# A change to a kernel

A Trainium2 kernel in Tile for eight cores. Each change is traced through the code before it is run; then its result is given, and at the end why.

## The inputs

From the reference program:

~~~python
kernel_name = 'mk_prb_d1_jaxref_r4_da2450'
~~~

The reference program's inputs, by name, type and shape, before any split over the cores:

~~~text
L0_attn_x: bfloat16 [32, 512, 256]
L0_attn_Wq: bfloat16 [256, 256]
L0_attn_bq: bfloat16 [256]
L0_attn_Wk: bfloat16 [256, 256]
L0_attn_bk: bfloat16 [256]
L0_attn_Wv: bfloat16 [256, 256]
L0_attn_bv: bfloat16 [256]
L0_attn_Wp: bfloat16 [256, 256]
L0_attn_bp: bfloat16 [256]
L0_attn_Wo: bfloat16 [256, 256]
L0_attn_bo: bfloat16 [256]
L0_attn_u: bfloat16 [1, 16, 1, 16]
L0_attn_v: bfloat16 [1, 16, 1, 16]
L0_ffn_gate_w: bfloat16 [256, 8]
L0_ffn_w1: bfloat16 [8, 256, 1024]
L0_ffn_w2: bfloat16 [8, 1024, 256]
~~~

## The kernel

This version passes the check below. Parts that the changes do not touch are left out, as marked.

~~~python
import numpy as np
import ml_dtypes
import concourse.bass as bass
from concourse import mybir
BF = mybir.dt.bfloat16
F32 = mybir.dt.float32
U16 = mybir.dt.uint16
ACTF = mybir.ActivationFunctionType
ALU = mybir.AluOpType
AX = mybir.AxisListType
NF = 44
KHI = 33
NR = 2 * NF - 1
NP = 88
EPS = 1e-5
def input_shard_spec():
    return {"L0_attn_x": (("core_a", "core_b", "hbm"), None, None)}
def _tables():
    idx = np.arange(128.0)
    w = 10000.0 ** (-2 * idx / 256)
    fr = np.concatenate([np.linspace(0, w[KHI], NF - KHI), w[:KHI]])
    mm = np.arange(512.0)
    E = np.concatenate([np.sin(mm[:, None] * w), np.cos(mm[:, None] * w)], 1)
    m = mm - 255.5
    B = np.concatenate([np.cos(m[:, None] * fr), np.sin(m[:, None] * fr[1:])], 1)
    M = np.linalg.lstsq(B, E, rcond=1e-13)[0]
    def tab(a):
        a = a[:, None] * fr
        return np.concatenate([np.cos(a), np.sin(a[:, 1:])], 1).T
    j = np.arange(512.0)
    EL = np.zeros((96, 512))
    EU = np.zeros((96, 512))
# ... lines 33 to 37 left out
    CS = np.zeros((96, 2, 512))
# ... lines 39 to 42 left out
    MX = np.zeros((256, 194))
# ... lines 44 to 48 left out
    BPI = np.zeros((1, 194))
# ... lines 50 to 52 left out
def _bf(a):
    return np.ascontiguousarray(a).astype(ml_dtypes.bfloat16)
def kernel(tc, ins, outs):
    nc = tc.nc
    PS = bass.MemoryType.PSUM
    DR = bass.MemoryType.DRAM
    out = outs[0]
    xin_d = ins["L0_attn_x"]
    EL, EU, CS, MX, BPI = _tables()
    p = np.arange(128)
    ident = np.eye(128)
    iota = np.tile(np.arange(128.0)[None], (128, 1))
# ... lines 65 to 71 left out
    for hf in range(2):
# ... lines 73 to 78 left out
    O_ID, O_IO, O_HM = 0, 128, 256
    O_BP = 4 * 194
# ... lines 81 to 83 left out
    etab_np = np.zeros((128, 4, 512))
    etab_np[0:96] = np.concatenate([EL[:, None], EU[:, None], CS], 1)
    mask_np = np.ascontiguousarray((p[:, None] > p[None, :126] + 1).astype(np.uint16))
    c16_d = nc.inline_tensor(_bf(c16_np), name="c16")
    mxc_d = nc.inline_tensor(_bf(mxc_np), name="mxc")
    c32_d = nc.inline_tensor(np.ascontiguousarray(c32_np), name="c32")
    zr_d = nc.inline_tensor(_bf(np.zeros((32, 4 * 514))), name="zrows")
    et_d = nc.inline_tensor(_bf(etab_np), name="etab")
    mk_d = nc.inline_tensor(mask_np, name="umask")
    vec, act, pool, pe, sp = nc.vector, nc.scalar, nc.gpsimd, nc.tensor, nc.sync
    with (
        tc.tile_pool(name="keep", bufs=1) as keep,
        tc.tile_pool(name="dram", bufs=1, space=DR) as dram,
    ):
        x_sb = keep.tile([128, 16, 256], BF, name="x_sb")
        for b in range(4):
            sp.dma_start(out=x_sb[:, 4 * b:4 * b + 4, :],
                         in_=xin_d[b].rearrange("(t p) d -> p t d", p=128))
        c32 = keep.tile([128, 132], F32, name="c32t")
        act.dma_start(out=c32[:], in_=c32_d[:])
        c16 = keep.tile([128, c16_np.shape[1]], BF, name="c16t")
        act.dma_start(out=c16[:], in_=c16_d[:])
        idb = c16[:, O_ID:O_ID + 128]
        iot = c16[:, O_IO:O_IO + 128]
        id32 = c32[:, 0:128]
        def wload(name, n, eng):
            t = keep.tile([128, 2, n], BF, name=name.lower() + "_w")
            eng.dma_start(out=t[:], in_=ins["L0_" + name].rearrange("(c p) n -> p c n", p=128))
            return t
        gw = wload("ffn_gate_w", 8, act)
        cols_b = keep.tile([128, 5, 2], BF, name="cols_b")
        for i, nm in enumerate(["attn_bq", "attn_bk", "attn_bv"]):
            pool.dma_start(out=cols_b[:, i, :], in_=ins["L0_" + nm].rearrange("(c p) -> p c", p=128))
        for i, nm in enumerate(["attn_u", "attn_v"]):
            pool.dma_start(out=cols_b[:, 3 + i, :],
                           in_=ins["L0_" + nm].rearrange("a h b q -> (a h b q)").rearrange("(c p) -> p c", p=128))
        wq = wload("attn_Wq", 256, sp)
        wk = wload("attn_Wk", 256, sp)
        wv = wload("attn_Wv", 256, sp)
        wp = wload("attn_Wp", 256, sp)
        wo = wload("attn_Wo", 256, sp)
        brow = keep.tile([1, 2, 256], BF, name="brow")
        sp.dma_start(out=brow[:, 0, :], in_=ins["L0_attn_bp"].rearrange("(a n) -> a n", a=1))
        sp.dma_start(out=brow[:, 1, :], in_=ins["L0_attn_bo"].rearrange("(a n) -> a n", a=1))
        umask = keep.tile([128, 126], U16, name="umask_t")
        sp.dma_start(out=umask[:], in_=mk_d[:])
        cst = keep.tile([96, 2, 512], BF, name="cst")
        sp.dma_start(out=cst[:], in_=et_d[0:96, 2:4, :])
        NG = 11
        KL = [keep.tile([128, 4, 512], BF, name=f"KL{i}") for i in range(2)]
        KU = [keep.tile([128, 4, 512], BF, name=f"KU{i}") for i in range(2)]
        GX = [keep.tile([128, 4, 514], BF, name=f"GX{i}") for i in range(NG)]
        PT = [keep.tile([128, 8 + 2048], BF, name=f"PT{i}") for i in range(3)]
        xn = keep.tile([128, 16, 256], BF, name="xn")
        qvT = keep.tile([128, 2, 2048], BF, name="qvT")
        V = keep.tile([128, 16, 16, 17], BF, name="V")
        EV = keep.tile([128, 16, 16, 17], BF, name="EV")
        E = keep.tile([128, 16, 16], BF, name="E")
        h2 = keep.tile([128, 4, 8, 256], BF, name="h2")
        pT = keep.tile([128, 4, 4, 8], F32, name="pT")
        pTb = keep.tile([128, 4, 4, 8], BF, name="pTb")
        posT = keep.tile([128, 4, 32], F32, name="posT")
        sdc = keep.tile([128, 16, 16], F32, name="sdc")
        ATz = keep.tile([128, 2, 2, 192], BF, name="ATz")
        bo_r = keep.tile([1, 256], BF, name="bo_r")
        ones = keep.tile([128, 128], BF, name="ones")
        vec.memset(ones[:], 1.0)
        qu_d = dram.tile([256, 2048], BF, name="qu_d")
        k_d = dram.tile([256, 2048], BF, name="k_d")
        pos_d = dram.tile([32, 512], BF, name="pos_d")
        y_d = [dram.tile([512, 256], BF, name=f"y_d{b}") for b in range(3)]
        r_d = [dram.tile([8, 128 * 1024], BF, name=f"r_d{b}") for b in range(3)]
        with (
            tc.tile_pool(name="pro", bufs=1) as pro,
            tc.tile_pool(name="prt", bufs=3) as prt,
            tc.tile_pool(name="pps", bufs=3, space=PS) as pps,
            tc.tile_pool(name="pps1", bufs=1, space=PS) as pps1,
        ):
            warm = pro.tile([128, 1], F32, name="warm")
            act.activation(warm[:], ones[:, 0:1], ACTF.Exp)
            mxc = pro.tile([128, mxc_np.shape[1]], BF, name="mxc_t")
            sp.dma_start(out=mxc[:], in_=mxc_d[:])
            mhalf = pro.tile([128, 16], F32, name="mhalf")
            pool.memset(mhalf[:], -0.5)
            mv = pro.tile([128, 16, 2], F32, name="mv")
            rstd = pro.tile([128, 16], F32, name="rstd")
            xT = pro.tile([128, 2, 2048], BF, name="xT")
            xnT = pro.tile([128, 2, 2048], BF, name="xnT")
            man = tc.manual_schedule(engines={mybir.EngineType.DVE, mybir.EngineType.Pool})
            man.__enter__()
            cols = pro.tile([128, 5, 2], F32, name="cols")
            pool.tensor_copy(cols[:], cols_b[:])
            bqu = pro.tile([128, 2], F32, name="bqu")
            bqv = pro.tile([128, 2], F32, name="bqv")
            pool.tensor_tensor(bqu[:], cols[:, 0, :], cols[:, 3, :], op=ALU.add)
            pool.tensor_tensor(bqv[:], cols[:, 0, :], cols[:, 4, :], op=ALU.add)
            def flip(src, dst, b):
                for d in range(2):
                    tp = pps.tile([128, 512], BF, name="tp", tag="tp", bufs=2)
                    for t in range(4):
                        pe.transpose(tp[:, t * 128:(t + 1) * 128],
                                     src[:, 4 * b + t, d * 128:(d + 1) * 128], idb)
                    act.copy(dst[:, d, b * 512:(b + 1) * 512], tp[:])
            gs = pps1.tile([128, 8], F32, name="gs", tag="m2")
            for d in range(2):
                pe.matmul(gs[:], ones[:], gw[:, d, :], start=(d == 0), stop=(d == 1))
            gss = pro.tile([128, 8], F32, name="gss")
            act.copy(gss[:], gs[:])
            zp = pps1.tile([128, 16, 8], F32, name="zp", tag="m1")
            for b in range(4):
                for t in range(4 * b, 4 * b + 4):
                    st = prt.tile([128, 6], F32, name="st")
# ... lines 196 to 206 left out
            z = pro.tile([128, 16, 8], F32, name="z")
# ... lines 208 to 212 left out
            zm = pro.tile([128, 16], F32, name="zm")
            vec.tensor_reduce(zm[:], z[:], axis=AX.X, op=ALU.max)
            vec.tensor_tensor(z[:], z[:], zm[:].unsqueeze(2).broadcast_to(B168), op=ALU.subtract)
            act.activation(z[:], z[:], ACTF.Exp)
            zs = pro.tile([128, 16], F32, name="zs")
            vec.tensor_reduce(zs[:], z[:], axis=AX.X, op=ALU.add)
            zr = pro.tile([128, 16], F32, name="zr")
            vec.reciprocal(zr[:], zs[:])
            vec.tensor_tensor(pT[:].rearrange("p t b e -> p b t e"), z[:].rearrange("p (b t) e -> p b t e", b=4),
                              zr[:].rearrange("p (b t) -> p b t", b=4).unsqueeze(3).broadcast_to([128, 4, 4, 8]),
                              op=ALU.mult)
            pool.tensor_copy(pTb[:], pT[:])
            pool.memset(V[:, :, :, 16:17], 1.0)
            for i in range(NG):
                pool.memset(GX[i][96:128, :, 0:1], 0.0)
                sp.dma_start(out=GX[i][64:96].rearrange("p h t -> p (h t)"), in_=zr_d[:])
            for i in range(3):
                pool.memset(PT[i][:, 0:8], 0.0)
            ptp = pps1.tile([32, 512], F32, name="ptp", tag="m3")
            for t in range(4):
                pe.transpose(ptp[:, t * 128:(t + 1) * 128], pT[:, t].rearrange("p b e -> p (b e)"), id32)
            pr = pro.tile([32, 512], F32, name="pr")
            act.copy(pr[:], ptp[:])
            one_r = pro.tile([32, 512], F32, name="one_r")
            pool.memset(one_r[:], 1.0)
            quT = pro.tile([128, 2, 2048], BF, name="quT")
            kT = pro.tile([128, 2, 2048], BF, name="kT")
            def project(c):
                cs = slice(c * 512, (c + 1) * 512)
                flip(xn, xnT, c)
                for hf in range(2):
                    hs = slice(hf * 128, (hf + 1) * 128)
                    pq = pps.tile([128, 512], F32, name="pq", tag="pq")
# ... lines 246 to 249 left out
                    pk = pps.tile([128, 512], F32, name="pk", tag="pq")
# ... lines 251 to 255 left out
                for t in range(4 * c, 4 * c + 4, 2):
                    pv = pps.tile([128, 2, 256], F32, name="pv", tag="pq")
# ... lines 258 to 262 left out
            def pos_proj():
                at_f = pro.tile([128, 2, 193], F32, name="at_f")
                for hf in range(2):
                    pa = pps1.tile([128, 194], F32, name="pa", tag="m2")
# ... lines 267 to 279 left out
                pb = pps1.tile([1, 256], F32, name="pb", tag="m2")
# ... lines 281 to 284 left out
            wk_a = pro.tile([32, 512], F32, name="wk_a")
            m8 = None
            for r in range(16):
                src = ptp if r == 0 else wk_a
                m8 = prt.tile([32, 8], F32, name="m8")
# ... lines 290 to 299 left out
            gt = pro.tile([32, 512], F32, name="gt")
            cnt = pro.tile([32, 1], F32, name="cnt")
            vec.tensor_scalar(gt[:], pr[:], thr, 0.0, op0=ALU.is_gt, op1=ALU.add, accum_out=cnt[:])
            eq = pro.tile([32, 512], F32, name="eq")
            vec.tensor_scalar(eq[:], pr[:], thr, None, op0=ALU.is_equal)
            need = pro.tile([32, 1], F32, name="need")
            vec.tensor_scalar(need[:], cnt[:], -1.0, 128.0, op0=ALU.mult, op1=ALU.add)
            ce = pro.tile([32, 512], F32, name="ce")
            vec.tensor_tensor_scan(ce[:], one_r[:], eq[:], 0.0, op0=ALU.mult, op1=ALU.add)
            vec.scalar_tensor_tensor(ce[:], ce[:], need[:], eq[:], op0=ALU.is_le, op1=ALU.mult)
            vec.tensor_tensor(gt[:], gt[:], ce[:], op=ALU.add)
            vec.tensor_tensor_scan(ce[:], one_r[:], gt[:], 0.0, op0=ALU.mult, op1=ALU.add)
            posb = pro.tile([32, 512], BF, name="posb")
            vec.tensor_tensor(posb[:], ce[:], gt[:], op=ALU.mult)
            sp.dma_start(out=pos_d[:], in_=posb[:])
            ptt = pps1.tile([128, 4, 32], BF, name="ptt", tag="m3")
            for t in range(4):
                pe.transpose(ptt[:, t, :], posb[:, t * 128:(t + 1) * 128], idb[0:32, 0:32])
            vec.tensor_copy(posT[:], ptt[:])
            man.__exit__(None, None, None)
            sp.dma_start(out=EV[0:127], in_=V[1:128])
            sp.dma_start(out=EV[127:128, 0:15], in_=V[0:1, 1:16])
            sp.dma_start(out=EV[127:128, 15:16], in_=V[0:1, 15:16])
            prd = pro.tile([128, 2, 2048], BF, name="prd")
            pool.memset(prd[:, :, 2047:2048], 0.0)
            for hf in range(2):
                pool.tensor_tensor(prd[:, hf, 0:2047], quT[:, hf, 0:2047], kT[:, hf, 1:2048], op=ALU.mult)
            psn = pps1.tile([128, 16, 16], F32, name="psn", tag="m1")
            for t in range(16):
                for hf in range(2):
                    pe.matmul(psn[:, t, :], prd[:, hf, t * 128:(t + 1) * 128],
                              c16[:, O_HM + 16 * hf:O_HM + 16 * hf + 16],
                              start=(hf == 0), stop=(hf == 1))
            vec.tensor_scalar(sdc[:], psn[:], 240.0, None, op0=ALU.min)
            act.activation(E[:], sdc[:], ACTF.Exp, scale=0.25)
            E4 = E[:].rearrange("p (b t) h -> p b t h", t=4)[:, :, 3, :]
            pool.tensor_scalar(E4, E4, c32[:, 131:132], None, op0=ALU.mult)
        with (
            tc.tile_pool(name="at", bufs=2) as at,
            tc.tile_pool(name="psG", bufs=2, space=PS) as psG,
        ):
            steps = [(b, hg, hh) for b in range(4) for hg in range(4) for hh in range(4)]
            N = len(steps)
            state = {}
            def load_q(g):
                b, hg = divmod(g, 4)
                gx = GX[g % NG]
                qsrc = qu_d[hg * 64:hg * 64 + 64, b * 512:(b + 1) * 512].rearrange("(h q) t -> q h t", q=16)
                sp.dma_start(out=gx[96:112, :, 0:512], in_=qsrc)
                sp.dma_start(out=gx[112:128, :, 1:513], in_=qsrc)
            def load_k(g):
                b, hg = divmod(g, 4)
                ksrc = k_d[hg * 64:hg * 64 + 64, b * 512:(b + 1) * 512].rearrange("(h q) t -> q h t", q=16)
                sp.dma_start(out=KL[g % 2][96:112, :, :], in_=ksrc)
                sp.dma_start(out=KU[g % 2][112:128, :, :], in_=ksrc)
            def unit_mm(u):
# ... lines 356 to 360 left out
                if wch == 0:
                    state["tt"] = [at.tile([NP, 2, 512], BF, name=f"tt{i}", tag=f"tt{i}") for i in range(2)]
                gas = []
                for i in range(2):
                    h = hg * 4 + pr_ + 2 * i
                    hf, r0, par = h // 8, 32 * ((h % 8) // 2), h % 2
                    ga = psG.tile([96, 512], F32, name="ga", tag="ga")
# ... lines 368 to 371 left out
            def unit_mul(u, i):
                wch = u % 2
                vec.tensor_tensor(state["tt"][i][:, wch, :], state["ga"][i][0:NP, :], cst[0:NP, wch, :], op=ALU.mult)
            def unit_adds(u):
                g, j = divmod(u, 4)
                pr_ = j // 2
                def one(i, tt):
                    pool.tensor_tensor(GX[g % NG][0:NP, pr_ + 2 * i, 0:512], tt[:, 0, :], tt[:, 1, :], op=ALU.add)
                return [lambda i=i, tt=state["tt"][i]: one(i, tt) for i in range(2)]
            def unit(u):
                unit_mm(u)
                unit_mul(u, 0)
                unit_mul(u, 1)
                if u % 2 == 1:
                    for f in unit_adds(u):
                        f()
            adds, stores = [], []
            PRE = 4 * (NG - 1)
            NU = 64
            with (
                tc.tile_pool(name="fw", bufs=2) as fw,
                tc.tile_pool(name="fs", bufs=2) as fs,
                tc.tile_pool(name="fps", bufs=1, space=PS) as fps,
                tc.tile_pool(name="fph", bufs=3, space=PS) as fph,
                tc.tile_pool(name="fpo", bufs=2, space=PS) as fpo,
                            ):
                for i in range(2):
                    for h in range(4):
                        sp.dma_start(out=KL[i][:, h, :], in_=et_d[:, 0, :])
                        sp.dma_start(out=KU[i][:, h, :], in_=et_d[:, 1, :])
                def weights(e):
                    w1 = fw.tile([128, 2, 1024], BF, name="w1")
                    sp.dma_start(out=w1[:], in_=ins["L0_ffn_w1"][e].rearrange("(c p) n -> p c n", p=128))
                    w2 = fw.tile([128, 8, 256], BF, name="w2")
                    sp.dma_start(out=w2[:], in_=ins["L0_ffn_w2"][e].rearrange("(c p) n -> p c n", p=128))
                    return w1, w2
                def sel_part(e, sel, b):
                    for t in range(4):
                        vec.tensor_scalar(sel[:, b, t, :], iot, posT[:, t, 8 * b + e:8 * b + e + 1], None,
                                          op0=ALU.is_equal)
                def gather(sel, xi, d):
                    px = fps.tile([128, 512], F32, name="px")
                    for b in range(4):
                        for t in range(4):
                            pe.matmul(px[:, b * 128:(b + 1) * 128], xn[:, 4 * b + t, d * 128:(d + 1) * 128],
                                      sel[:, b, t, :], start=(t == 0), stop=(t == 3))
                    act.copy(xi[:, d, :], px[:])
                def gates(e, sel):
                    pg = fpo.tile([128, 4], F32, name="pg", tag="po")
                    for b in range(4):
                        for t in range(4):
                            pe.matmul(pg[:, b:b + 1], sel[:, b, t, :], pTb[:, t, b, e:e + 1],
                                      start=(t == 0), stop=(t == 3))
                    g = fs.tile([128, 4], F32, name="g")
                    vec.tensor_copy(g[:], pg[:])
                    return g
                def experts():
                    todo_u = list(range(PRE))
                    def go():
                        if todo_u:
                            unit(todo_u.pop(0))
                    w = weights(0)
                    sel = fs.tile([128, 4, 4, 128], BF, name="sel")
                    for b in range(4):
                        sel_part(0, sel, b)
                    xi = fs.tile([128, 2, 512], BF, name="xi")
                    gather(sel, xi, 0)
                    gather(sel, xi, 1)
                    g = gates(0, sel)
                    for e in range(8):
                        w1, w2 = w
                        more = e < 7
                        if more:
                            w = weights(e + 1)
                            sel = fs.tile([128, 4, 4, 128], BF, name="sel")
                            xi2 = fs.tile([128, 2, 512], BF, name="xi")
                        for t in (2 * e, 2 * e + 1):
                            pool.tensor_tensor(EV[:, t], EV[:, t],
                                               E[:, t, :].unsqueeze(2).broadcast_to([128, 16, 17]), op=ALU.mult)
                        hid = fs.tile([128, 8, 512], BF, name="hid")
                        for f in range(8):
                            ph = fph.tile([128, 512], F32, name="ph")
                            for d in range(2):
                                pe.matmul(ph[:], w1[:, d, f * 128:(f + 1) * 128], xi[:, d, :],
                                          start=(d == 0), stop=(d == 1))
                            act.activation(hid[:, f, :], ph[:], ACTF.Gelu_apprx_tanh)
                            if f == 3:
                                go()
                            if f % 2 == 0 and more:
                                sel_part(e + 1, sel, f // 2)
                        if more:
                            gather(sel, xi2, 0)
                        go()
                        for b in range(0, 4, 2):
                            po = fpo.tile([128, 2, 256], F32, name="po", tag="po")
                            for k in range(2):
                                for f in range(8):
                                    pe.matmul(po[:, k, :], hid[:, f, (b + k) * 128:(b + k + 1) * 128], w2[:, f, :],
                                              start=(f == 0), stop=(f == 7))
                                if b == 0:
                                    go()
                            vec.tensor_scalar(h2[:, b, e, :], po[:, 0, :], g[:, b:b + 1], None, op0=ALU.mult)
                            act.activation(h2[:, b + 1, e, :], po[:, 1, :], ACTF.Copy, scale=g[:, b + 1:b + 2])
                            if b == 0 and more:
                                gather(sel, xi2, 1)
                                g2 = gates(e + 1, sel)
                            if b == 0:
                                go()
                        if more:
                            xi, g = xi2, g2
                ET = mybir.EngineType
                with tc.manual_schedule(engines={ET.PE, ET.DVE, ET.Activation, ET.Pool}):
                    experts()
            with (
                tc.tile_pool(name="rc", bufs=1) as rc,
                tc.tile_pool(name="psS", bufs=4, space=PS) as psS,
                tc.tile_pool(name="psU", bufs=1, space=PS) as psU,
                tc.tile_pool(name="psA", bufs=1, space=PS) as psA,
            ):
                every = [rc.tile([128, 8, 2, 256], BF, name=f"ev{k}") for k in range(2)]
                def stage_u(n):
                    b, hg, hh = steps[n]
                    if hh == 0 and n + 4 < N:
                        load_k(n // 4 + 1)
                    ku, gx = KU[(n // 4) % 2], GX[(n // 4) % NG]
                    U = psU.tile([128, 4, 126], F32, name="U", tag="U")
                    for t in range(4):
                        c = 128 * t
                        pe.matmul(U[:, t, :], ku[:, hh, c:c + 128], gx[:, hh, c + 1:c + 127], start=True, stop=True)
                    state["U", n] = U
                def stage_s(n):
                    b, hg, hh = steps[n]
                    kl, ku, gx = KL[(n // 4) % 2], KU[(n // 4) % 2], GX[(n // 4) % NG]
                    stage_u(n)
                    U = state.pop(("U", n))
                    pt = PT[n % 3]
                    u = PRE + n
                    for t in range(4):
                        c = 128 * t
                        S = psS.tile([128, 512], F32, name="S", tag="S")
                        if t > 0:
                            pe.matmul(S[:, 0:c], ku[:, hh, c:c + 128], gx[:, hh, 1:c + 1], start=True, stop=False,
                                      skip_group_check=True)
                        pe.matmul(S[:, c:512], kl[:, hh, c:c + 128], gx[:, hh, c:512], start=(t == 0), stop=True,
                                  skip_group_check=True)
                        vec.copy_predicated(S[:, c:c + 126], umask[:], U[:, t, :])
                        act.activation(pt[:, 8 + 512 * t:8 + 512 * t + 512], S[:], ACTF.Exp, scale=0.25)
                    if u < NU:
                        unit_mm(u)
                        unit_mul(u, 0)
                        unit_mul(u, 1)
                    if adds:
                        adds.pop(0)()
                    if u < NU and u % 2 == 1:
                        adds.extend(unit_adds(u))
                    pa = pt[:, 7:7 + 129]
                    dg = bass.AP(pa.tensor, pa.offset, [list(pa.ap[0]), [640, 4], [1, 129]])
                    pool.affine_select(dg, dg, [[0, 4], [1, 129]], ALU.not_equal, 0.0, base=0, channel_multiplier=-1)
                def stage_o(n):
                    b, hg, hh = steps[n]
                    h = hg * 4 + hh
                    pt = PT[n % 3]
                    if hh == 0:
                        av = state["av"] = psA.tile([128, 4, 4, 17], F32, name="av", tag="av")
                        for s in range(4):
                            pe.matmul(av[:, s], idb, EV[:, 4 * b + s, 4 * hg:4 * hg + 4, :],
                                      start=(s == 0), stop=False, skip_group_check=True)
                    av = state["av"]
                    for t in range(4):
                        for s in range(4):
                            o = 8 + 512 * t + 128 * s
                            pe.matmul(av[:, s, hh, :], pt[:, o:o + 128], V[:, 4 * b + t, h, :],
                                      start=False, stop=(t == 3), skip_group_check=True)
                    if hh == 3:
                        if hg == 0:
                            state["ctx"] = rc.tile([128, 4, 256], BF, name="ctx", bufs=2)
                        ctx = state["ctx"]
                        rec = at.tile([128, 4, 4], F32, name="rec")
                        vec.reciprocal(rec[:], av[:, :, :, 16])
                        vec.tensor_tensor(
                            ctx[:, :, hg * 64:hg * 64 + 64].rearrange("p s (h q) -> p s h q", q=16),
                            av[:, :, :, 0:16], rec[:].unsqueeze(3).broadcast_to([128, 4, 4, 16]), op=ALU.mult)
                def prep_sel(b):
                    pbc = rc.tile([128, 8, 512], BF, name="pbc", bufs=1)
                    sp.dma_start(out=pbc[:], in_=pos_d[8 * b:8 * b + 8, :].rearrange("(a e) t -> a e t", a=1)
                                 .broadcast_to([128, 8, 512]))
                    selT = rc.tile([128, 8, 512], BF, name="selT", bufs=1)
                    state["pbc"] = pbc
                    state["selT"] = selT
                    state["y"] = rc.tile([128, 4, 256], BF, name="y", bufs=2)
                    state["cT"] = rc.tile([128, 2, 512], BF, name="cT", bufs=2)
                def part_sel(k):
                    vec.tensor_scalar(state["selT"][:, 2 * k:2 * k + 2, :], state["pbc"][:, 2 * k:2 * k + 2, :],
                                      c32[:, 130:131], None, op0=ALU.is_equal)
                def scatter(b, s, po, last):
                    selT = state["selT"]
                    for e in range(8):
                        pe.matmul(po[:], selT[:, e, s * 128:(s + 1) * 128], h2[:, b, e, :], start=(e == 0),
                                  stop=last and e == 7)
                def out_t(b, hf):
                    ctx, cT = state["ctx"], state["cT"]
                    tp = psS.tile([128, 512], BF, name="tpc", tag="S")
                    for s in range(4):
                        pe.transpose(tp[:, s * 128:(s + 1) * 128], ctx[:, s, hf * 128:(hf + 1) * 128], idb)
                    act.copy(cT[:, hf, :], tp[:])
                def out_s(b, s, pre):
                    po = psS.tile([128, 256], F32, name="po2", tag="S")
                    if not pre:
                        scatter(b, s, po, False)
                    cT = state["cT"]
                    for hf in range(2):
                        pe.matmul(po[:], cT[:, hf, s * 128:(s + 1) * 128], wo[:, hf, :], start=(pre and hf == 0),
                                  stop=(pre and hf == 1))
                    if not pre:
                        pe.matmul(po[:], ones[0:1, :], bo_r[:], start=False, stop=True)
                    base = state["y0"][:, s, :] if pre else x_sb[:, 4 * b + s, :]
                    vec.tensor_tensor(state["y"][:, s, :], po[:], base, op=ALU.add)
                def pre_s(b, s):
                    if s == 0:
                        state["y0"] = rc.tile([128, 4, 256], F32, name="y0")
                    po = psS.tile([128, 256], F32, name="po2", tag="S")
                    scatter(b, s, po, False)
                    pe.matmul(po[:], ones[0:1, :], bo_r[:], start=False, stop=True)
                    vec.tensor_tensor(state["y0"][:, s, :], po[:], x_sb[:, 4 * b + s, :], op=ALU.add)
                def send(b):
                    y = state["y"]
                    if b < 3:
                        sp.dma_start(out=y_d[b][:].rearrange("(t p) d -> p t d", p=128), in_=y[:])
                        with tc.collective(replica_groups=[list(range(8))], shared_outs=[r_d[b][:]], sems=1) as cc:
                            (recv,) = cc.sems
                            inc = cc.remote_dma_broadcast_einops(
                                r_d[b][:].flatten(), y_d[b][:].flatten(), remote_sem=recv, repeat="R c -> S (R c)")
                            cc.wait_inc(recv, inc, acquire=[r_d[b][:]])
                        stores.extend(
                            lambda r=r: sp.dma_start(out=out[4 * r + b].flatten().rearrange("(p c) -> p c", p=16),
                                                     in_=r_d[b][r].rearrange("(p c) -> p c", p=16))
                            for r in range(8))
                        return
                    with tc.collective(replica_groups=[list(range(8))], shared_outs=[every[0][:], every[1][:]],
                                       sems=2) as cc:
                        for k in range(2):
                            cc.remote_dma_broadcast_einops(
                                every[k][:].rearrange("p r t d -> p r (t d)"),
                                y[:, 2 * k:2 * k + 2, :].rearrange("p t d -> p (t d)"),
                                remote_sem=cc.sems[k], repeat="R p f -> S p R f")
                        for k in range(2):
                            cc.wait_inc(cc.sems[k], 16, acquire=[every[k][:]])
                    ov = out.rearrange("(r b) (k t p) d -> b k p r t d", b=4, k=2, p=128)
                    for k in range(2):
                        for r in range(8):
                            (sp if r % 2 else act).dma_start(out=ov[b][k][:, r], in_=every[k][:, r])
                ET = mybir.EngineType
                with tc.manual_schedule(engines={ET.PE, ET.DVE, ET.Activation, ET.Pool, ET.SP}):
                    todo = []
                    load_k(0)
                    for n in range(N):
# ... lines 628 to 631 left out
                        for _ in range(2 if b == 3 else 1):
                            if stores and (k >= 12 or k < 4):
                                stores.pop(0)()
                        if k == 1 and b > 0:
                            todo += [lambda b=b, hf=hf: out_t(b - 1, hf) for hf in range(2)]
                            todo += [lambda b=b, s=s: out_s(b - 1, s, False) for s in range(4)]
                            todo += [lambda b=b: send(b - 1)]
                        if k == 8:
                            todo.append(lambda b=b: prep_sel(b))
                            todo += [lambda k=k: (part_sel(k), part_sel(k + 1)) for k in (0, 2)]
                            if b == 3:
                                todo += [lambda b=b, s=s: pre_s(b, s) for s in range(4)]
                                todo.append(lambda b=b: out_t(b, 0))
                        if todo:
                            todo.pop(0)()
                    stage_o(N - 2)
                    stage_o(N - 1)
                    out_t(3, 1)
                    for s in range(4):
                        out_s(3, s, True)
                    send(3)
                    while stores:
                        stores.pop(0)()
~~~

## The check

Each version is built for the chip and then run in the instruction-level simulator with its race detector on. The run must end, and the outputs must be finite and agree with the reference within bounds. A version can fail by a data race, a semaphore race, a deadlock, NaN or inf, wrong values, a read of memory that it has not written, or a refusal by the build. The simulator fills memory that was never written with NaN and refuses most reads of bytes that still belong to an earlier tile. Tile gives a tile its slot at its first write; tiles of one tag take their slots in the order in which the code first writes them, while other ready work may be reordered; a deadlock over slots is found when the kernel is built.

## Change 1, to the kernel above

~~~diff
--- before.py
+++ after.py
@@ -95,10 +95,6 @@
         tc.tile_pool(name="keep", bufs=1) as keep,
         tc.tile_pool(name="dram", bufs=1, space=DR) as dram,
     ):
-        x_sb = keep.tile([128, 16, 256], BF, name="x_sb")
-        for b in range(4):
-            sp.dma_start(out=x_sb[:, 4 * b:4 * b + 4, :],
-                         in_=xin_d[b].rearrange("(t p) d -> p t d", p=128))
         c32 = keep.tile([128, 132], F32, name="c32t")
         act.dma_start(out=c32[:], in_=c32_d[:])
         c16 = keep.tile([128, c16_np.shape[1]], BF, name="c16t")
@@ -117,23 +113,12 @@
         for i, nm in enumerate(["attn_u", "attn_v"]):
             pool.dma_start(out=cols_b[:, 3 + i, :],
                            in_=ins["L0_" + nm].rearrange("a h b q -> (a h b q)").rearrange("(c p) -> p c", p=128))
-        wq = wload("attn_Wq", 256, sp)
-        wk = wload("attn_Wk", 256, sp)
-        wv = wload("attn_Wv", 256, sp)
-        wp = wload("attn_Wp", 256, sp)
-        wo = wload("attn_Wo", 256, sp)
-        brow = keep.tile([1, 2, 256], BF, name="brow")
-        sp.dma_start(out=brow[:, 0, :], in_=ins["L0_attn_bp"].rearrange("(a n) -> a n", a=1))
-        sp.dma_start(out=brow[:, 1, :], in_=ins["L0_attn_bo"].rearrange("(a n) -> a n", a=1))
-        umask = keep.tile([128, 126], U16, name="umask_t")
-        sp.dma_start(out=umask[:], in_=mk_d[:])
-        cst = keep.tile([96, 2, 512], BF, name="cst")
-        sp.dma_start(out=cst[:], in_=et_d[0:96, 2:4, :])
-        NG = 11
+        NG = 16
         KL = [keep.tile([128, 4, 512], BF, name=f"KL{i}") for i in range(2)]
         KU = [keep.tile([128, 4, 512], BF, name=f"KU{i}") for i in range(2)]
-        GX = [keep.tile([128, 4, 514], BF, name=f"GX{i}") for i in range(NG)]
-        PT = [keep.tile([128, 8 + 2048], BF, name=f"PT{i}") for i in range(3)]
+        GP = [keep.tile([128, 2, 4, 514], BF, name=f"GP{i}") for i in range(2)]
+        GX = [GP[i // 2][:, i % 2] for i in range(4)]
+        GX += [keep.tile([128, 4, 514], BF, name=f"GX{i}")[:] for i in range(4, NG)]
         xn = keep.tile([128, 16, 256], BF, name="xn")
         qvT = keep.tile([128, 2, 2048], BF, name="qvT")
         V = keep.tile([128, 16, 16, 17], BF, name="V")
@@ -159,6 +144,22 @@
             tc.tile_pool(name="pps", bufs=3, space=PS) as pps,
             tc.tile_pool(name="pps1", bufs=1, space=PS) as pps1,
         ):
+            x_sb = pro.tile([128, 16, 256], BF, name="x_sb")
+            for b in range(4):
+                sp.dma_start(out=x_sb[:, 4 * b:4 * b + 4, :],
+                             in_=xin_d[b].rearrange("(t p) d -> p t d", p=128))
+            wq = wload("attn_Wq", 256, sp)
+            wk = wload("attn_Wk", 256, sp)
+            wv = wload("attn_Wv", 256, sp)
+            wp = wload("attn_Wp", 256, sp)
+            wo = wload("attn_Wo", 256, sp)
+            brow = keep.tile([1, 2, 256], BF, name="brow")
+            sp.dma_start(out=brow[:, 0, :], in_=ins["L0_attn_bp"].rearrange("(a n) -> a n", a=1))
+            sp.dma_start(out=brow[:, 1, :], in_=ins["L0_attn_bo"].rearrange("(a n) -> a n", a=1))
+            umask = keep.tile([128, 126], U16, name="umask_t")
+            sp.dma_start(out=umask[:], in_=mk_d[:])
+            cst = keep.tile([96, 2, 512], BF, name="cst")
+            sp.dma_start(out=cst[:], in_=et_d[0:96, 2:4, :])
             warm = pro.tile([128, 1], F32, name="warm")
             act.activation(warm[:], ones[:, 0:1], ACTF.Exp)
             mxc = pro.tile([128, mxc_np.shape[1]], BF, name="mxc_t")
@@ -226,8 +227,6 @@
             for i in range(NG):
                 pool.memset(GX[i][96:128, :, 0:1], 0.0)
                 sp.dma_start(out=GX[i][64:96].rearrange("p h t -> p (h t)"), in_=zr_d[:])
-            for i in range(3):
-                pool.memset(PT[i][:, 0:8], 0.0)
             ptp = pps1.tile([32, 512], F32, name="ptp", tag="m3")
             for t in range(4):
                 pe.transpose(ptp[:, t * 128:(t + 1) * 128], pT[:, t].rearrange("p b e -> p (b e)"), id32)
@@ -386,11 +385,11 @@
                     for f in unit_adds(u):
                         f()
             adds, stores = [], []
-            PRE = 4 * (NG - 1)
+            PRE = 56
             NU = 64
             with (
                 tc.tile_pool(name="fw", bufs=2) as fw,
-                tc.tile_pool(name="fs", bufs=2) as fs,
+                tc.tile_pool(name="fs", bufs=1) as fs,
                 tc.tile_pool(name="fps", bufs=1, space=PS) as fps,
                 tc.tile_pool(name="fph", bufs=3, space=PS) as fph,
                 tc.tile_pool(name="fpo", bufs=2, space=PS) as fpo,
@@ -422,7 +421,7 @@
                         for t in range(4):
                             pe.matmul(pg[:, b:b + 1], sel[:, b, t, :], pTb[:, t, b, e:e + 1],
                                       start=(t == 0), stop=(t == 3))
-                    g = fs.tile([128, 4], F32, name="g")
+                    g = fs.tile([128, 4], F32, name="g", bufs=2)
                     vec.tensor_copy(g[:], pg[:])
                     return g
                 def experts():
@@ -455,28 +454,25 @@
                                 pe.matmul(ph[:], w1[:, d, f * 128:(f + 1) * 128], xi[:, d, :],
                                           start=(d == 0), stop=(d == 1))
                             act.activation(hid[:, f, :], ph[:], ACTF.Gelu_apprx_tanh)
-                            if f == 3:
+                            if f in (2, 5):
                                 go()
                             if f % 2 == 0 and more:
                                 sel_part(e + 1, sel, f // 2)
+                        go()
                         if more:
                             gather(sel, xi2, 0)
-                        go()
                         for b in range(0, 4, 2):
                             po = fpo.tile([128, 2, 256], F32, name="po", tag="po")
                             for k in range(2):
+                                go()
                                 for f in range(8):
                                     pe.matmul(po[:, k, :], hid[:, f, (b + k) * 128:(b + k + 1) * 128], w2[:, f, :],
                                               start=(f == 0), stop=(f == 7))
-                                if b == 0:
-                                    go()
-                            vec.tensor_scalar(h2[:, b, e, :], po[:, 0, :], g[:, b:b + 1], None, op0=ALU.mult)
-                            act.activation(h2[:, b + 1, e, :], po[:, 1, :], ACTF.Copy, scale=g[:, b + 1:b + 2])
+                            for k in range(2):
+                                act.activation(h2[:, b + k, e, :], po[:, k, :], ACTF.Copy, scale=g[:, b + k:b + k + 1])
                             if b == 0 and more:
                                 gather(sel, xi2, 1)
                                 g2 = gates(e + 1, sel)
-                            if b == 0:
-                                go()
                         if more:
                             xi, g = xi2, g2
                 ET = mybir.EngineType
@@ -488,7 +484,15 @@
                 tc.tile_pool(name="psU", bufs=1, space=PS) as psU,
                 tc.tile_pool(name="psA", bufs=1, space=PS) as psA,
             ):
-                every = [rc.tile([128, 8, 2, 256], BF, name=f"ev{k}") for k in range(2)]
+                every = [GP[k][:].rearrange("p a h c -> p (a h c)")[:, 0:4096]
+                         .rearrange("p (r t d) -> p r t d", r=8, t=2) for k in range(2)]
+                PT = [rc.tile([128, 8 + 2048], BF, name=f"PT{i}") for i in range(3)]
+                for i in range(3):
+                    vec.memset(PT[i][:, 0:8], 0.0)
+                xr = rc.tile([128, 16, 256], BF, name="xr")
+                for b in range(4):
+                    sp.dma_start(out=xr[:, 4 * b:4 * b + 4, :],
+                                 in_=xin_d[b].rearrange("(t p) d -> p t d", p=128))
                 def stage_u(n):
                     b, hg, hh = steps[n]
                     if hh == 0 and n + 4 < N:
@@ -544,8 +548,8 @@
                                       start=False, stop=(t == 3), skip_group_check=True)
                     if hh == 3:
                         if hg == 0:
-                            state["ctx"] = rc.tile([128, 4, 256], BF, name="ctx", bufs=2)
-                        ctx = state["ctx"]
+                            state["ctx", b] = rc.tile([128, 4, 256], BF, name="ctx", bufs=2)
+                        ctx = state["ctx", b]
                         rec = at.tile([128, 4, 4], F32, name="rec")
                         vec.reciprocal(rec[:], av[:, :, :, 16])
                         vec.tensor_tensor(
@@ -555,44 +559,43 @@
                     pbc = rc.tile([128, 8, 512], BF, name="pbc", bufs=1)
                     sp.dma_start(out=pbc[:], in_=pos_d[8 * b:8 * b + 8, :].rearrange("(a e) t -> a e t", a=1)
                                  .broadcast_to([128, 8, 512]))
-                    selT = rc.tile([128, 8, 512], BF, name="selT", bufs=1)
                     state["pbc"] = pbc
-                    state["selT"] = selT
-                    state["y"] = rc.tile([128, 4, 256], BF, name="y", bufs=2)
-                    state["cT"] = rc.tile([128, 2, 512], BF, name="cT", bufs=2)
                 def part_sel(k):
+                    if k == 0:
+                        state["selT"] = rc.tile([128, 8, 512], BF, name="selT", bufs=1)
                     vec.tensor_scalar(state["selT"][:, 2 * k:2 * k + 2, :], state["pbc"][:, 2 * k:2 * k + 2, :],
                                       c32[:, 130:131], None, op0=ALU.is_equal)
-                def scatter(b, s, po, last):
-                    selT = state["selT"]
-                    for e in range(8):
-                        pe.matmul(po[:], selT[:, e, s * 128:(s + 1) * 128], h2[:, b, e, :], start=(e == 0),
-                                  stop=last and e == 7)
                 def out_t(b, hf):
-                    ctx, cT = state["ctx"], state["cT"]
-                    tp = psS.tile([128, 512], BF, name="tpc", tag="S")
+                    if hf == 0:
+                        state["cT"] = rc.tile([128, 2, 512], BF, name="cT", bufs=1)
+                    ctx, cT = state["ctx", b], state["cT"]
+                    tp = psG.tile([128, 512], BF, name="tpc", tag="ga")
                     for s in range(4):
                         pe.transpose(tp[:, s * 128:(s + 1) * 128], ctx[:, s, hf * 128:(hf + 1) * 128], idb)
                     act.copy(cT[:, hf, :], tp[:])
-                def out_s(b, s, pre):
-                    po = psS.tile([128, 256], F32, name="po2", tag="S")
-                    if not pre:
-                        scatter(b, s, po, False)
+                def out_s(b, s):
+                    if s == 0:
+                        state["y"] = rc.tile([128, 4, 256], BF, name="y", bufs=1)
+                    po = psG.tile([128, 256], F32, name="po2", tag="ga")
                     cT = state["cT"]
                     for hf in range(2):
-                        pe.matmul(po[:], cT[:, hf, s * 128:(s + 1) * 128], wo[:, hf, :], start=(pre and hf == 0),
-                                  stop=(pre and hf == 1))
-                    if not pre:
-                        pe.matmul(po[:], ones[0:1, :], bo_r[:], start=False, stop=True)
-                    base = state["y0"][:, s, :] if pre else x_sb[:, 4 * b + s, :]
-                    vec.tensor_tensor(state["y"][:, s, :], po[:], base, op=ALU.add)
-                def pre_s(b, s):
+                        pe.matmul(po[:], cT[:, hf, s * 128:(s + 1) * 128], wo[:, hf, :], start=(hf == 0),
+                                  stop=(hf == 1))
+                    vec.tensor_tensor(state["y"][:, s, :], po[:], state["y0", b][:, s, :], op=ALU.add)
+                def pre_a(b, s):
                     if s == 0:
-                        state["y0"] = rc.tile([128, 4, 256], F32, name="y0")
-                    po = psS.tile([128, 256], F32, name="po2", tag="S")
-                    scatter(b, s, po, False)
-                    pe.matmul(po[:], ones[0:1, :], bo_r[:], start=False, stop=True)
-                    vec.tensor_tensor(state["y0"][:, s, :], po[:], x_sb[:, 4 * b + s, :], op=ALU.add)
+                        state["y0", b] = rc.tile([128, 4, 256], F32, name="y0", bufs=2)
+                    po = state["po"] = psG.tile([128, 256], F32, name="po2", tag="ga")
+                    pe.matmul(po[:], ones[0:1, :], bo_r[:], start=True, stop=False)
+                    for e in range(4):
+                        pe.matmul(po[:], state["selT"][:, e, s * 128:(s + 1) * 128], h2[:, b, e, :], start=False,
+                                  stop=False)
+                def pre_b(b, s):
+                    po = state["po"]
+                    for e in range(4, 8):
+                        pe.matmul(po[:], state["selT"][:, e, s * 128:(s + 1) * 128], h2[:, b, e, :], start=False,
+                                  stop=(e == 7))
+                    vec.tensor_tensor(state["y0", b][:, s, :], po[:], xr[:, 4 * b + s, :], op=ALU.add)
                 def send(b):
                     y = state["y"]
                     if b < 3:
@@ -607,48 +610,51 @@
                                                      in_=r_d[b][r].rearrange("(p c) -> p c", p=16))
                             for r in range(8))
                         return
-                    with tc.collective(replica_groups=[list(range(8))], shared_outs=[every[0][:], every[1][:]],
+                    with tc.collective(replica_groups=[list(range(8))], shared_outs=[every[0], every[1]],
                                        sems=2) as cc:
                         for k in range(2):
                             cc.remote_dma_broadcast_einops(
-                                every[k][:].rearrange("p r t d -> p r (t d)"),
+                                every[k].rearrange("p r t d -> p r (t d)"),
                                 y[:, 2 * k:2 * k + 2, :].rearrange("p t d -> p (t d)"),
                                 remote_sem=cc.sems[k], repeat="R p f -> S p R f")
                         for k in range(2):
-                            cc.wait_inc(cc.sems[k], 16, acquire=[every[k][:]])
+                            cc.wait_inc(cc.sems[k], 16, acquire=[every[k]])
                     ov = out.rearrange("(r b) (k t p) d -> b k p r t d", b=4, k=2, p=128)
                     for k in range(2):
                         for r in range(8):
                             (sp if r % 2 else act).dma_start(out=ov[b][k][:, r], in_=every[k][:, r])
                 ET = mybir.EngineType
                 with tc.manual_schedule(engines={ET.PE, ET.DVE, ET.Activation, ET.Pool, ET.SP}):
-                    todo = []
                     load_k(0)
+                    prep_sel(0)
                     for n in range(N):
                         stage_s(n)
                         if n > 1:
                             stage_o(n - 2)
                         b, k = divmod(n, 16)
                         for _ in range(2 if b == 3 else 1):
-                            if stores and (k >= 12 or k < 4):
+                            if stores and (k >= 11 or k < 4):
                                 stores.pop(0)()
-                        if k == 1 and b > 0:
-                            todo += [lambda b=b, hf=hf: out_t(b - 1, hf) for hf in range(2)]
-                            todo += [lambda b=b, s=s: out_s(b - 1, s, False) for s in range(4)]
-                            todo += [lambda b=b: send(b - 1)]
-                        if k == 8:
-                            todo.append(lambda b=b: prep_sel(b))
-                            todo += [lambda k=k: (part_sel(k), part_sel(k + 1)) for k in (0, 2)]
-                            if b == 3:
-                                todo += [lambda b=b, s=s: pre_s(b, s) for s in range(4)]
-                                todo.append(lambda b=b: out_t(b, 0))
-                        if todo:
-                            todo.pop(0)()
+                        if 4 <= k < 8:
+                            part_sel(k - 4)
+                        if b > 0 and k == 2:
+                            out_t(b - 1, 1)
+                        if b > 0 and k in (3, 4):
+                            out_s(b - 1, 2 * k - 6)
+                            out_s(b - 1, 2 * k - 5)
+                        if b > 0 and k == 5:
+                            send(b - 1)
+                        if 8 <= k:
+                            (pre_b if k % 2 else pre_a)(b, (k - 8) // 2)
+                        if k == 15:
+                            out_t(b, 0)
+                            if b < 3:
+                                prep_sel(b + 1)
                     stage_o(N - 2)
                     stage_o(N - 1)
                     out_t(3, 1)
                     for s in range(4):
-                        out_s(3, s, True)
+                        out_s(3, s)
                     send(3)
                     while stores:
                         stores.pop(0)()
~~~

### Trace

1. The hunks, in order.
   - `x_sb` leaves `keep`.
   - The weight, `brow`, `umask` and `cst` loads move below. `NG` goes 11 to 16. `GX[0..3]` become views of two `GP` tiles. `PT` leaves `keep`.
   - `x_sb` is now a `pro` tile; the moved loads run with `pro` open, still into `keep`.
   - The Pool memset of `PT` goes.
   - `PRE = 56`; `fs` goes to one buffer, with `g` at two. `go()` is re-spaced, and both `h2` halves go to ScalarE.
   - `every` becomes a view of `GP`. `PT` and `xr` come from `rc`, and `PT` gets a DVE memset.
   - `ctx` and `y0` are keyed by `b`. `selT`, `cT` and `y` get one buffer, `y0` two. `tpc` and `po2` move from tag `S` to tag `ga`.
   - The scatter splits into `pre_a` and `pre_b`. A fixed schedule replaces `todo`.

2. Unit count. Each expert now calls `go()` at f = 2 and 5, once after the f loop, and once per `k` in both `b` trips: 2 + 1 + 4 = 7, so 8 experts give 56 = `PRE`. The main loop runs `u = 56 + n`, so n = 0..7 makes units 56..63, which are g = 14 and 15. Group 14 is first read at n = 56. The adds of u = 63 enter at n = 7 and pop at n = 8 and 9. With `NG = 16`, no `GX` is reused between groups.

3. Does `fs` at one buffer close a cycle?
   - `sel` for e+1 is first written at f = 0 of trip e. Its old readers, the second `gather` and `gates(e)`, were issued in trip e-1.
   - `xi2` is written by `act.copy` after all sixteen `ph` matmuls that read `xi`.
   - `hid` of trip e+1 waits only for the `po` matmuls of trip e.
   - `g2` is written while `g` is still to be read at b = 2, and `bufs=2` covers that.
   Every release comes from an earlier instruction, so no cycle forms.

4. Tag `ga`, two slots.
   - At n = 0..7 both `ga` tiles end in the `unit_mul` of the same step.
   - `pre_a` at k = 8 opens `po2` and `pre_b` at k = 9 ends it, with no `ga` tile first written between them.
   - At k = 15 `pre_b` comes before `out_t(b, 0)`.
   - k = 2, 3 and 4 with b > 0 hold short tiles only.
   Banks: psG 2 + psS 4 + psU 1 + psA 1 = 8. The `po2` group starts with the bias matmul at `start=True` over all 256 columns, and the eight later matmuls accumulate into that bank alone. This closes.

5. Data order in the new schedule.
   - `out_t(b, 0)` at k = 15 reads columns 0..127 of `ctx`, groups 0 and 1. `stage_o` has by then reached step k = 13, so both are written.
   - `out_t(b-1, 1)` at k = 2 follows `stage_o` of the last step, which ran at k = 1.
   - `out_s` covers s = 0, 1 at k = 3 and s = 2, 3 at k = 4; `send` follows at k = 5.
   - `part_sel(k - 4)` fills `selT` pairs 0..3 at k = 4..7, before `pre_a` at k = 8.
   - `prep_sel(b + 1)` at k = 15 follows the last `pbc` reader at k = 7.
   - Stores: k = 11..15 and 0..3 give nine places for eight. In block 3 each step pops up to two, giving ten.
   All of these close.

6. Can a peer write into `GP` while this core still reads `GX[0..3]`? Those are read only by steps 0..15. `every` names the first 4096 of 4112 elements per partition, and `shared_outs=[every[0], every[1]]` declares them to the collective, whose ready signal follows earlier accesses of the same tile. The stores wait through `acquire=[every[k]]`. No fault appears.

7. `PT` and `xr`: columns 0..7 are written by `vec.memset(PT[i][:, 0:8], 0.0)` and the rest by the four Exp activations. The diagonal view ends at 7 + 1920 + 128 = 2055, inside 2056. `xr` is loaded from `xin_d` before `pre_b` reads it. Engines and dtypes are legal: ScalarE reads `po` from PSUM with a per-partition scale.

8. Space, in bytes per partition with 32-byte padding. The Trainium skill's SBUF page puts trn2 at 224 KiB active less 16 KiB of descriptor scratch, about 208 KiB = 212992.
   `keep` after the change:
   - c32 544, c16 at least 576, gw 32, cols_b 32, five weights 5120, brow 1024, umask 256, cst 2048: 9632.
   - KL and KU 16384.
   - GP 2 × 8224 and twelve GX at 4128: 65984.
   - xn and qvT 16384; V and EV 17408; E 512; h2 16384.
   - pT, pTb, posT, sdc, ATz, bo_r, ones: 4608.
   - Sum 147296.
   The old `keep` had 11 × 4128 + 8192 + 3 × 4128 = 65984 in place of the new GX, so it was also 147296. Taking `x_sb` and `PT` out is exactly eaten by the larger GX set.

9. `rc` phase: PT 12384, xr 8192, pbc 8192, selT 8192, ctx 4096, cT 2048, y 2048, y0 8192 = 53344. With `at` at 8320 (tt 8192, rec 128), the total is 208960 and fits. Expert phase: 147296 + 8320 + 16384 (fw) + 14400 (fs) = 186400, which fits.

10. `pro` phase.
   - Six tiles of 8192 (x_sb, xT, xnT, quT, kT, prd): 49152.
   - Six of 2048 (pr, one_r, wk_a, gt, eq, ce): 12288.
   - posb 1024, at_f 1568.
   - Small tiles (warm, mhalf, mv, rstd, cols, bqu, bqv, gss, z, zm, zs, zr, cnt, need): 1216.
   - `st` and `m8` in `prt`: 192.
   - Sum 65440 without `mxc`.
   With `keep` that makes 212736, only 256 bytes under the limit before `mxc` is counted. The width of `mxc_np` is on left-out lines, but `O_BP = 4 * 194` is a column offset into a bf16 constant table, either `mxc` or `c16`, so at least 1552 bytes more are needed if it lies in `mxc`, and about 1376 more if in `c16`. Either way the total passes 212992. With 970 columns in `mxc` (1952 bytes) it is 214688, 1696 over.

11. Does the sum count something dead? `xT` is printed only as a declaration. Its writer would lie in the left-out part of the `zp` loop, where the gating matmul needs transposed input and `flip(src, dst, b)` takes a destination. The writer of `at_f` is likewise inside the left-out part of `pos_proj`. Each tag keeps its own slots for the life of the pool, so `x_sb` cannot share with `prd`. The old total on the same count was 206496, which fits; the 8192 bytes of `x_sb` now added to `pro` are what cross the line.

12. Weighing. Ordering, slots, banks and the aliased `every` all close. The one fault met is space while `keep` and `pro` are open together, and it would be met at build time before any run. The doubts are the left-out widths and the "about" in the usable size. The forecast is that the build finds no room for the `pro` tiles.

Verdict before the run: the build refuses it (chance of passing: 40 in 100).

### Result

The version was refused by the build.

~~~text
ValueError: Not enough space for pool "pro" with 65.625 kb per partition, max_allocated=0 in MemoryType.SB. There was 64 kb per partition left
Pool allocated at kernel.py:165
~~~

## Trying a fix

Step 10 found this. Its sum less `prt`'s 192, with 1952 for `mxc`, is 67200 bytes, the message's 65.625 kb against 64 kb left. `x_sb` in `pro` set it off. Its readers precede `prd`, of equal size, so one shared tag returns 8192 bytes.

~~~diff
--- before.py
+++ after.py
@@ -145,5 +145,5 @@
             tc.tile_pool(name="pps1", bufs=1, space=PS) as pps1,
         ):
-            x_sb = pro.tile([128, 16, 256], BF, name="x_sb")
+            x_sb = pro.tile([128, 16, 256], BF, name="x_sb", tag="xprd")
             for b in range(4):
                 sp.dma_start(out=x_sb[:, 4 * b:4 * b + 4, :],
@@ -320,5 +320,5 @@
             sp.dma_start(out=EV[127:128, 0:15], in_=V[0:1, 1:16])
             sp.dma_start(out=EV[127:128, 15:16], in_=V[0:1, 15:16])
-            prd = pro.tile([128, 2, 2048], BF, name="prd")
+            prd = pro.tile([128, 2, 2048], BF, name="prd", tag="xprd")
             pool.memset(prd[:, :, 2047:2048], 0.0)
             for hf in range(2):
~~~

`pro` falls to 59008 bytes, its size before the change, and `keep` is unchanged, so `prt` fits again. The first write of `prd` waits for readers of `x_sb`, none of which depends on `prd`, so no cycle forms. The later phases fit by step 9. The remaining risk is a fault behind the refusal, perhaps in the `GP` views or the collective; the recount of slots and order found none. Chance of passing: 80 in 100.

The patched version passed the check.

The run confirms that the shared tag cures the overflow and that the change's other lines pass the check; the patched version was not run on a chip. What it gives up is that the Pool memset of `prd`'s last column now waits for the readers of `x_sb`. After the change no reader of `x_sb` is on a printed line, so the claim that they all precede `prd` rests on left-out lines and on the pass.

## Why change 1 failed

The rule comes from the message: a pool must fit in what the pools already open leave. Before the change `x_sb` stood in `keep`, so `pro` had one 8192-byte tile fewer and fitted. `keep` would have had room to give when `x_sb` and `PT` left it, but `NG = 16` spends that room on `GX` to the byte.

On a chip. The build refuses this version, so no program exists and nothing reaches a chip.

The trace in hindsight. Steps 8, 10 and 11 decided it, by the right cause. Step 10 is slightly off in its total: by the message `pro` alone is 1664 over, and with the 192 bytes of `prt`, a separate pool that its 65440 counts, "1696 over" should be 1856; `pro` without `mxc` is 65248. The printed tiles of `keep` leave 65696, while the message shows 65536; the 160 between lie on left-out lines or in the usable size, which step 8 gave as "about".

The width of `mxc` was a guess over left-out lines in step 10. The message bears it out: 1952 is what 970 padded columns take if no other `pro` tile stands on a left-out line. Only 160 bytes of `keep` are unexplained, too few for the 1376 more in `c16`, so that alternative falls away.

Step 11 is right that `x_sb` and `prd` cannot share under tags of their own. The patched version gives them one tag, and the pass shows that space was the only fault the check had to find.

To carry over. When a change moves a tile from one pool to another or makes a pool larger, add up, in bytes per partition, all the pools that are open together, and check whether the room freed has been spent on something else, here a larger `GX` set.
